# Tidying the tensor-engine helpers and moving the wait on the output store in the ScalarE loop

A Trainium2 kernel in raw Bass, reviewed for correctness before it was run.

## The reference

~~~python
import numpy as np
import jax
import jax.numpy as jnp
def _softmax(x, axis=-1):
    return jax.nn.softmax(x, axis=axis)
def _gelu(x):
    return jax.nn.gelu(x, approximate=True)
def _silu(x):
    return jax.nn.silu(x)
def _sigmoid(x):
    return jax.nn.sigmoid(x)
def _layernorm(x, axis=-1, eps=1e-05):
    m = jnp.mean(x, axis=axis, keepdims=True)
    v = jnp.var(x, axis=axis, keepdims=True)
    return (x - m) / jnp.sqrt(v + eps)
def _scatter_add(tgt, idx, src, axis=0):
    return tgt.at[idx].add(src)
def _segment_sum(src, seg, n):
    return jax.ops.segment_sum(src, seg, n)
kernel_name = 'mk_adj_resnorm_d1_adj_r2_c5ffcf'
def setup_inputs(seed: int=0):
    np.random.seed(seed)
    _w = jnp.asarray
    def _rec_inputs():
        import jax
        import jax.numpy as jnp
        _gk = jax.random.key(seed)
        x = -0.000929 + 1 * jax.random.normal(jax.random.fold_in(_gk, 1), (8192, 64), jnp.float32)
        _w = (1.0 + jnp.arange(8192, dtype=jnp.float32)) ** (-0.5)
        _w = _w / _w.mean()
        _pij = jnp.clip(0.00195312 * _w[:, None] * _w[None, :], 0.0, 1.0)
        _a = jax.random.uniform(jax.random.fold_in(_gk, 2), (8192, 8192)) < _pij
        _a = jnp.logical_or(_a, jnp.eye(8192, dtype=bool))
        _af = _a.astype(jnp.float32)
        _af = _af * jax.random.uniform(jax.random.fold_in(_gk, 3), (8192, 8192), jnp.float32, 0.05, 1)
        adj = _af
        return (x, adj)
    x, adj = _rec_inputs()
    def _L0_gnn_setup():
        import jax, jax.numpy as jnp
        import numpy as np
        P_DROP = 0.1
        key = jax.random.key(seed)
        k1, k2, k3 = jax.random.split(key, 3)
        N, D = (8192, 64)
        x = jax.random.normal(k1, (N, D), dtype=jnp.float32)
        adj = jax.random.uniform(k2, (N, N), dtype=jnp.float32)
        u = jax.random.uniform(k3, (N, D), dtype=jnp.float32)
        return {'x': x, 'adj': adj, 'u': u}
    _L0_gnn_all = _L0_gnn_setup()
    _L0_gnn_in = {k: v for k, v in _L0_gnn_all.items() if k in ('u',)}
    del _L0_gnn_all
    return {'x': x, 'adj': adj, 'L0_gnn_u': _L0_gnn_in['u']}
def reference(x, adj, L0_gnn_u):
    import jax
    import jax.numpy as jnp
    def _L0_gnn_ref(x, adj, u):
        import jax, jax.numpy as jnp
        import numpy as np
        P_DROP = 0.1
        keep = (u >= P_DROP).astype(x.dtype)
        x_drop = x * keep / (1.0 - P_DROP)
        return jnp.matmul(adj, x_drop)
    x = _layernorm(x + _L0_gnn_ref(x, adj, L0_gnn_u), axis=-1)
    return x
_drawn_inputs = setup_inputs
def setup_inputs(seed=0):
    import zlib
    import numpy as np
    out = dict(_drawn_inputs(seed))
    spreads = {}
    factors = {}
    for name, (base, spread) in spreads.items():
        noise = np.random.default_rng([zlib.crc32(name.encode()), seed]).standard_normal(out[name].shape)
        drawn = base * np.exp(spread * noise) if base else spread * noise
        out[name] = jnp.asarray(drawn.astype(out[name].dtype))
    for name, factor in factors.items():
        out[name] = (out[name] * factor).astype(out[name].dtype)
    return out
~~~

## The kernel before

This version passed the check below.

~~~python
from contextlib import ExitStack
import concourse.bass as bass
from concourse import mybir
P = 128
N = 8192
D = 64
ROWS = N // P
HALF = 512
CHUNK = 2 * HALF
CHUNKS = N // CHUNK
CB = CHUNK // P
TB = 4
TILES = ROWS // TB
SLOTS = 8
ROUNDS = CHUNKS * TILES // SLOTS
XPARTS = 4
XB = ROWS // XPARTS
P_DROP = 0.1
EPS = 1e-5
def build(nc, x, adj_tiles, u, out):
    f32 = mybir.dt.float32
    ALU = mybir.AluOpType
    ACT = mybir.ActivationFunctionType
    AX = mybir.AxisListType
    x_rows = x.rearrange("(p b) d -> p (b d)", p=P)
    u_rows = u.rearrange("(p b) d -> p (b d)", p=P)
    out_rows = out.rearrange("(p b) d -> p (b d)", p=P)
    with ExitStack() as ctx:
        def sb(name, shape):
            return ctx.enter_context(nc.sbuf_tensor(name, shape, f32))
        def sem(name):
            return ctx.enter_context(nc.semaphore(name))
        adj_ring = sb("adj_ring", [P, SLOTS, TB, CHUNK])
        x_sb = sb("x_sb", [P, ROWS * D])
        xd = sb("xd", [P, ROWS, D])
        xd_flat = xd[:, :, :].rearrange("p b d -> p (b d)")
        ident = sb("ident", [P, P])
        aggT = sb("aggT", [P, 2, HALF])
        z = sb("z", [P, 2, CB, D])
        y = sb("y", [P, 2, CB, D])
        sq = sb("sq", [P, CB, D])
        row_sum = sb("row_sum", [P, CB])
        sq_sum = sb("sq_sum", [P, CB])
        var = sb("var", [P, CB])
        std = sb("std", [P, CB])
        rstd = sb("rstd", [P, CB])
        acc = [ctx.enter_context(nc.psum_tensor(f"acc{i}", [P, HALF], f32)) for i in range(2)]
        agg = [ctx.enter_context(nc.psum_tensor(f"agg{i}", [P, CB * D], f32)) for i in range(2)]
        x_loaded = [sem(f"x_loaded{i}") for i in range(XPARTS)]
        adj_loaded = [sem(f"adj_loaded{i}") for i in range(SLOTS)]
        tile_used = sem("tile_used")
        mask_ready = sem("mask_ready")
        xd_ready = sem("xd_ready")
        ident_zero = sem("ident_zero")
        ident_ready = sem("ident_ready")
        acc_copied = sem("acc_copied")
        agg_ready = sem("agg_ready")
        dve_step = sem("dve_step")
        squares_ready = sem("squares_ready")
        std_ready = sem("std_ready")
        out_stored = sem("out_stored")
        RESID, SUM, CENTER, SQSUM, VAR, RSTD, SCALE = range(1, 8)
        DVE_STEPS = 7
        block = ctx.enter_context(nc.Block())
        @block.sync
        def _(sp):
            for i in range(XPARTS):
                part = slice(i * XB * D, (i + 1) * XB * D)
                sp.dma_start(xd_flat[:, part], u_rows[:, part]).then_inc(x_loaded[i], 16)
                sp.dma_start(x_sb[:, part], x_rows[:, part]).then_inc(x_loaded[i], 16)
                if i == 0:
                    sp.dma_start(adj_ring[:, 0], adj_tiles[0]).then_inc(adj_loaded[0], 16)
            for s in range(1, SLOTS):
                sp.dma_start(adj_ring[:, s], adj_tiles[s]).then_inc(adj_loaded[s], 16)
            with sp.Fori(1, ROUNDS) as r:
                for s in range(SLOTS):
                    sp.wait_ge(tile_used, (r - 1) * SLOTS + s + 1)
                    sp.dma_start(adj_ring[:, s], adj_tiles[r * SLOTS + s]).then_inc(adj_loaded[s], 16)
        @block.gpsimd
        def _(pool):
            nc.gpsimd.memset(ident[:, :], 0.0).then_inc(ident_zero, 1)
            pool.wait_ge(ident_zero, 1)
            nc.gpsimd.affine_select(out=ident[:, :], in_=ident[:, :], compare_op=ALU.not_equal, fill=1.0,
                                    base=0, pattern=[[-1, P]], channel_multiplier=1).then_inc(ident_ready, 1)
        def multiply(pe, g, bank, first_chunk=False):
            for t in range(TILES):
                pe.wait_ge(adj_loaded[t % SLOTS], (g * (TILES // SLOTS) + t // SLOTS + 1) * 16)
                for b in range(TB):
                    k = t * TB + b
                    if first_chunk and k % XB == 0:
                        pe.wait_ge(xd_ready, k // XB + 1)
                    for h in range(2):
                        last = nc.tensor.matmul(bank[h * D:(h + 1) * D, :], xd[:, k, :],
                                                adj_ring[:, t % SLOTS, b, h * HALF:(h + 1) * HALF],
                                                start=(k == 0), stop=(k == ROWS - 1))
                last.then_inc(tile_used, 1)
                if t == TILES - 1:
                    pass
        def turn_back(pe, g, par):
            pe.wait_ge(acc_copied, g + 1)
            if g is not None:
                pass
            for k in range(HALF // P):
                last = nc.tensor.transpose(agg[par][:, k * P:(k + 1) * P],
                                           aggT[:, par, k * P:(k + 1) * P], ident[:, :])
            last.then_inc(agg_ready, 1)
        @block.tensor
        def _(pe):
            pe.wait_ge(ident_ready, 1)
            pe.wait_ge(xd_ready, XPARTS)
            with pe.Fori(0, CHUNKS // 2) as gg:
                for par in range(2):
                    multiply(pe, gg * 2 + par, acc[par])
                    turn_back(pe, gg * 2 + par, par)
        @block.scalar
        def _(act):
            with act.Fori(0, CHUNKS // 2) as gg:
                for par in range(2):
                    g = gg * 2 + par
                    act.wait_ge(tile_used, (g + 1) * TILES)
                    nc.scalar.copy(aggT[:, par, :], acc[par][:, :]).then_inc(acc_copied, 1)
                    act.wait_ge(out_stored, g * 16)
                    act.wait_ge(dve_step, g * DVE_STEPS + CENTER)
                    nc.scalar.activation(sq[:, :, :], z[:, par], ACT.Square).then_inc(squares_ready, 1)
                    act.wait_ge(dve_step, g * DVE_STEPS + VAR)
                    nc.scalar.activation(std[:, :], var[:, :], ACT.Sqrt).then_inc(std_ready, 1)
                    act.wait_ge(dve_step, g * DVE_STEPS + SCALE)
                    rows = bass.ds(g * (CB * D), CB * D)
                    act.dma_start(out_rows[:, rows], y[:, par].rearrange("p b d -> p (b d)")).then_inc(out_stored, 16)
            act.wait_ge(out_stored, 16 * CHUNKS)
        @block.vector
        def _(dve):
            for i in range(XPARTS):
                part = slice(i * XB * D, (i + 1) * XB * D)
                dve.wait_ge(x_loaded[i], 32)
                nc.vector.tensor_scalar(xd_flat[:, part], xd_flat[:, part], P_DROP, 1.0 / (1.0 - P_DROP),
                                        ALU.is_ge, ALU.mult).then_inc(mask_ready, 1)
                dve.wait_ge(mask_ready, i + 1)
                nc.vector.tensor_tensor(xd_flat[:, part], x_sb[:, part], xd_flat[:, part],
                                        ALU.mult).then_inc(xd_ready, 1)
            with dve.Fori(0, CHUNKS // 2) as gg:
                for par in range(2):
                    g = gg * 2 + par
                    done = g * DVE_STEPS
                    z3 = z[:, par]
                    def over_d(stat):
                        return stat[:, :].unsqueeze(2).to_broadcast([P, CB, D])
                    dve.wait_ge(agg_ready, g + 1)
                    nc.vector.tensor_tensor(z3, agg[par][:, :].rearrange("p (b d) -> p b d", d=D),
                                            x_sb[:, bass.ds(g * (CB * D), CB * D)].rearrange("p (b d) -> p b d", d=D),
                                            ALU.add).then_inc(dve_step, 1)
                    dve.wait_ge(dve_step, done + RESID)
                    nc.vector.tensor_reduce(row_sum[:, :], z3, AX.X, ALU.add).then_inc(dve_step, 1)
                    dve.wait_ge(dve_step, done + SUM)
                    nc.vector.scalar_tensor_tensor(z3, over_d(row_sum), -1.0 / D, z3,
                                                   ALU.mult, ALU.add).then_inc(dve_step, 1)
                    dve.wait_ge(squares_ready, g + 1)
                    nc.vector.tensor_reduce(sq_sum[:, :], sq[:, :, :], AX.X, ALU.add).then_inc(dve_step, 1)
                    dve.wait_ge(dve_step, done + SQSUM)
                    nc.vector.tensor_scalar(var[:, :], sq_sum[:, :], 1.0 / D, EPS,
                                            ALU.mult, ALU.add).then_inc(dve_step, 1)
                    dve.wait_ge(std_ready, g + 1)
                    nc.vector.reciprocal(rstd[:, :], std[:, :]).then_inc(dve_step, 1)
                    dve.wait_ge(dve_step, done + RSTD)
                    nc.vector.tensor_tensor(y[:, par], z3, over_d(rstd), ALU.mult).then_inc(dve_step, 1)
def kernel(x, adj, L0_gnn_u):
    import numpy as np
    import concourse.bacc as bacc
    from concourse.bass_utils import run_bass_kernel_spmd
    f32 = mybir.dt.float32
    adj_tiles = np.asarray(adj).reshape(P, CHUNKS, HALF // P, 2, P, TILES, TB).transpose(1, 5, 4, 6, 3, 2, 0)
    adj_tiles = np.ascontiguousarray(adj_tiles).reshape(CHUNKS * TILES, P, TB, CHUNK)
    nc = bacc.Bacc("TRN2", target_bir_lowering=False, num_devices=1)
    arrays = {"x": np.ascontiguousarray(x), "adj_tiles": adj_tiles, "u": np.ascontiguousarray(L0_gnn_u)}
    args = [nc.dram_tensor(n, a.shape, f32, kind="ExternalInput").ap() for n, a in arrays.items()]
    out = nc.dram_tensor("out", (N, D), f32, kind="ExternalOutput").ap()
    build(nc, *args, out)
    r = run_bass_kernel_spmd(nc, [arrays], core_ids=[0])
    return r.results[0]["out"]
~~~

## The change

The kernel computes dropout, a dense adjacency matmul, a residual add and a layer norm, streaming the adjacency matrix through an eight-slot ring in eight chunks of 1024 output rows. The change removes helper code that no call uses: the `first_chunk` parameter and two empty branches. It also puts the wait for an output store directly behind the store that it concerns, inside the ScalarE loop. That one wait replaces both the wait ahead of the next chunk's squares and the final wait after the loop.

~~~diff
--- before.py
+++ after.py
@@ -81,26 +81,20 @@
             nc.gpsimd.memset(ident[:, :], 0.0).then_inc(ident_zero, 1)
             pool.wait_ge(ident_zero, 1)
             nc.gpsimd.affine_select(out=ident[:, :], in_=ident[:, :], compare_op=ALU.not_equal, fill=1.0,
                                     base=0, pattern=[[-1, P]], channel_multiplier=1).then_inc(ident_ready, 1)
-        def multiply(pe, g, bank, first_chunk=False):
+        def multiply(pe, g, bank):
             for t in range(TILES):
                 pe.wait_ge(adj_loaded[t % SLOTS], (g * (TILES // SLOTS) + t // SLOTS + 1) * 16)
                 for b in range(TB):
                     k = t * TB + b
-                    if first_chunk and k % XB == 0:
-                        pe.wait_ge(xd_ready, k // XB + 1)
                     for h in range(2):
                         last = nc.tensor.matmul(bank[h * D:(h + 1) * D, :], xd[:, k, :],
                                                 adj_ring[:, t % SLOTS, b, h * HALF:(h + 1) * HALF],
                                                 start=(k == 0), stop=(k == ROWS - 1))
                 last.then_inc(tile_used, 1)
-                if t == TILES - 1:
-                    pass
         def turn_back(pe, g, par):
             pe.wait_ge(acc_copied, g + 1)
-            if g is not None:
-                pass
             for k in range(HALF // P):
                 last = nc.tensor.transpose(agg[par][:, k * P:(k + 1) * P],
                                            aggT[:, par, k * P:(k + 1) * P], ident[:, :])
             last.then_inc(agg_ready, 1)
@@ -118,17 +112,16 @@
                 for par in range(2):
                     g = gg * 2 + par
                     act.wait_ge(tile_used, (g + 1) * TILES)
                     nc.scalar.copy(aggT[:, par, :], acc[par][:, :]).then_inc(acc_copied, 1)
-                    act.wait_ge(out_stored, g * 16)
                     act.wait_ge(dve_step, g * DVE_STEPS + CENTER)
                     nc.scalar.activation(sq[:, :, :], z[:, par], ACT.Square).then_inc(squares_ready, 1)
                     act.wait_ge(dve_step, g * DVE_STEPS + VAR)
                     nc.scalar.activation(std[:, :], var[:, :], ACT.Sqrt).then_inc(std_ready, 1)
                     act.wait_ge(dve_step, g * DVE_STEPS + SCALE)
                     rows = bass.ds(g * (CB * D), CB * D)
                     act.dma_start(out_rows[:, rows], y[:, par].rearrange("p b d -> p (b d)")).then_inc(out_stored, 16)
-            act.wait_ge(out_stored, 16 * CHUNKS)
+                    act.wait_ge(out_stored, (g + 1) * 16)
         @block.vector
         def _(dve):
             for i in range(XPARTS):
                 part = slice(i * XB * D, (i + 1) * XB * D)
~~~

## The check

The check is the build for the chip, then a run in the instruction-level simulator with its race detector on. The run must end, and the outputs must be finite and agree with the reference within bounds. The ways it can end:

A. it passes
B. a data race: two accesses to the same memory (SBUF, PSUM or DRAM) that nothing orders, a PSUM bank conflict among them
C. a semaphore race: a wait that different increments can meet, or an increment or clear that is not ordered with a wait and can change what the wait sees
D. deadlock or hang: instructions wait on each other for ever, whether the build finds the cycle, the simulator stops, or the run times out
E. NaN or inf turns up in an output or on the way
F. wrong values: finite, but they differ from the reference by more than the check allows
G. a read of memory that was never written or still holds another tile's data, or an access out of bounds
H. the build refuses the kernel: no space, an operand or instruction that the hardware rules do not allow, or a check of the builder such as low-precision accumulation
I. the chip stops the program with an error

## The review, before the run

**Counts.** `CHUNKS` is 8, `TILES` 16, `ROUNDS` 16. The ScalarE loop runs 4 trips of two chunks, so `g` goes from 0 to 7.

**Store semaphore `out_stored` (the moved line, least trust).**
- Only ScalarE's `act.dma_start(out_rows[:, rows], ...)` increments it, by 16 per chunk.
- The new wait `act.wait_ge(out_stored, (g + 1) * 16)` follows that DMA on the issuing queue and asks for 16, 32, ..., 128. After chunk g exactly 16(g+1) have been issued, so every wait can be met.
- The next store is issued only after the wait. One store is in flight at a time, and no partial count from a second DMA can satisfy the wait.
- The last trip asks for 128, which is what the removed `16 * CHUNKS` asked for, so the kernel still ends after the last store has landed.
- The value is an expression in the loop register, like `(g + 1) * TILES` just above it.

**`y[:, par]` reuse.** The store of chunk g reads it and VectorE writes it again at chunk g+2. That write follows `dve.wait_ge(std_ready, g + 1)`, here g+3. The matching Sqrt is behind chunk g's store wait in ScalarE order. The old code gave the same ordering one step later, so the new edge is at least as strong.

**Deadlock.** The earlier stop delays ScalarE's copy of chunk g+1 until store g lands.
- The store needs only `y`, which was finished at `SCALE`, so it depends on no later work.
- PE may run `multiply` for g+1 meanwhile and then stops at `acc_copied >= g+2`.
- SP stops when the ring is full. ScalarE resumes when the DMA completes, so no cycle forms.

**PSUM.**
- `acc[par]` is overwritten by chunk g+2 only after PE has passed `pe.wait_ge(acc_copied, g + 1)` for chunk g. While ScalarE copies `acc[par]`, PE can only be in the other `acc` bank.
- `agg[par]` is rewritten at g+2 after `acc_copied >= g+3`. That copy follows ScalarE's wait for `SCALE` of g+1, hence VectorE's read of chunk g.
- Each of the four tensors is 512 fp32 wide, one 2 KiB bank.

**SBUF shared by engines.**
- `aggT[:, par]` is rewritten at g+2, after ScalarE saw `CENTER` of g, which needs `agg_ready` from the transposes.
- `sq` is rewritten after `CENTER` of g+1, which follows `SQSUM` of g in VectorE order with waits between them.
- `var` and `std` alternate through `VAR` and `std_ready`; VectorE's waits on `dve_step` cover `row_sum`, `sq_sum` and `rstd`.
- `z[:, par]` is rewritten at g+2; VectorE passed `squares_ready >= g+1` in chunk g, so the Square read is over.
- None of these orderings used the removed wait.

**Removed helper code.**
- The only call is `multiply(pe, gg * 2 + par, acc[par])`. `first_chunk` was always False, so its `xd_ready` waits were never emitted. `pe.wait_ge(xd_ready, XPARTS)` still stands before the loop.
- The branches on `t == TILES - 1` and `g is not None` held only `pass`. The emitted PE stream is unchanged.

**Adjacency ring.** Tile `r * SLOTS + s` is loaded after `tile_used >= (r - 1) * SLOTS + s + 1`. PE waits for `(g*2 + t//8 + 1) * 16`, which reaches 256 at the end against 16 loads of 16 per slot. This is unchanged.

**Shapes, indices, numerics.** No operand, layout, dtype or arithmetic instruction changes. `rows` covers 512 columns per chunk, and 8 × 512 = 4096 = `ROWS * D`, so the output is fully written.

The remaining doubt is a register-valued wait as the last statement of a loop body, which this kernel did not have before. Nothing shown forbids it. The cost is only time: store latency now delays the next accumulator copy.

Chances: A 96%, B 1%, C 1%, D 0.6%, E 0.2%, F 0.4%, G 0.2%, H 0.5%, I 0.1%.

Forecast: A

## The result

The version passed the check.

## Which parts matter

Each of these was run through the same check:

- the change without its part at lines 122 to 122 (from `act.wait_ge(out_stored, g * 16)`) of the kernel before: passed the check
- the change without its part at lines 130 to 130 (from `act.wait_ge(out_stored, 16 * CHUNKS)`) of the kernel before: failed with a data race ("RaceCondition: Single-core race (core 0) / WRITE(y) without proper synchronization with prior op READ(y) that updates out_stored to 16, but this WRITE only waited on out_stored >= 0. The prior op is SDMA packets on HWDGE queue of Activation (qActDynamicHW) engines 0,1,2,3,4,5,6,7,8,9,10,11,12,13,14,15 (#0 on engine 0). / Prior Instruction I-533 : ACT DMACopy out=[dt.float32@out_set:R[Activation_tmp_531][[4096, 128], [1, 512]], R64[Activation_bcreg1_lo:Activation_bcreg1_hi]] in=[dt.float32@y_set:[[1024, 128], [1, 512]], R64[Activation_bcreg1_lo:Activation")

## Why

The risky place is the reuse of `y`. VectorE writes `y[:, par]` and ScalarE's DMA reads it, and the half is written again two chunks later. Before the change, that reuse was guarded by `act.wait_ge(out_stored, g * 16)` ahead of the Square. After it, the guard is `act.wait_ge(out_stored, (g + 1) * 16)` behind the store.

The chain for chunk g is as follows.
- ScalarE issues the store of `y[:, par]`, then waits for 16(g+1), so the store has landed before ScalarE goes on.
- In chunk g+2 ScalarE issues the Sqrt that increments `std_ready` to g+3.
- VectorE reaches `nc.vector.tensor_tensor(y[:, par], z3, over_d(rstd), ALU.mult)` in chunk g+2 only after `dve.wait_ge(std_ready, g + 1)`, which asks for g+3 there.

The write therefore follows the end of the DMA's read. In the old code the wait for store g stood in chunk g+1, which still came before that Sqrt.

The two partial runs and the run of the whole change settle which line carries the order. The check passed with the old wait at line 122 kept beside the new one, and it passed for the whole change without that line, so the old wait is redundant once the new one is present.

With the new wait left out, no wait on `out_stored` remained inside the loop. Only the final wait after the loop was left, and the run failed with a data race. The message names a write to `y` against a DMA's read of `y` that "updates out_stored to 16, but this WRITE only waited on out_stored >= 0".

Each store adds 16, so the update to 16 belongs to the store of g = 0. By the code, the next write to the same half is in g = 2, though the message as printed does not show the trip of the write. The final wait could not help, since it stands after every rewrite of `y`.

That run also shows that the other waits do not cover the DMA. `dve_step >= ... + SCALE` orders the store after the write of `y`; nothing but `out_stored` reports that the read has ended.

The counts are sound. Only the stores that ScalarE issues increment `out_stored`, and a store is issued only after the previous one has been waited for. When the wait for 16(g+1) is entered, exactly 16(g+1) have been issued, so it can be met and only by complete stores. The last trip, g = 7, asks for 128 = `16 * CHUNKS`, so the kernel still waits for its last store.

A small slip would be to keep `g * 16` in the new place (not run). Two stores could then be in flight on one semaphore, so early increments of the later store could stand in for missing ones of the earlier. The last wait would ask for 112, and nothing would wait for the last store.

No cycle arises. Later in ScalarE's order than the wait stands the copy of chunk g+1, which PE awaits in `turn_back`. The store that ScalarE is waiting for needs only `y`, already finished at `SCALE`, and nothing from PE or SP.

The removed helper code emitted nothing. The one call left `first_chunk` False, and the other branches held only `pass`. `pe.wait_ge(xd_ready, XPARTS)` still guards the matmuls. No run isolates this part; the reading of the code and the pass of the whole agree.

The evidence does not settle the cost. ScalarE now sits through each store before it copies the next accumulator, and no timing is shown.

## On a chip

No chip run is shown. The Trainium skill's page on DMA says that only the full increment of 16 means all data has landed, and that two DMAs in flight on one semaphore can pass a wait early; with one store in flight and a wait for its full count, the code meets that rule. How much time the exposed store latency costs on a chip is not shown.

## The review in hindsight

The forecast was right. The deciding step was the `y[:, par]` paragraph, which traced the rewrite through `std_ready` to the Sqrt and from there to "behind chunk g's store wait". The run without the new wait failed on exactly that buffer, which confirms that the review put its least trust in the right semaphore. Its remark that none of the SBUF orderings it lists "used the removed wait" fits too, since the reported race is on `y`, which is not in that list, and the whole change passed.

One statement is inaccurate, though harmless: "While ScalarE copies `acc[par]`, PE can only be in the other `acc` bank." By code order, `multiply` for chunk g is followed at once by `turn_back` for the same chunk, whose first line is `pe.wait_ge(acc_copied, g + 1)`. PE is therefore stopped at that wait during the copy and writes neither `acc` bank. The conclusion, that the copy meets no matmul in its bank, holds more strongly than stated.

The remaining doubt, a register-valued wait as the last statement of a loop body, was closed by the pass, as far as the check reaches.

## What to carry to other kernels

When a wait on a DMA's completion is moved or removed, find the next write to the buffer that the DMA reads and trace every step from that write back to a wait on that DMA's semaphore. A final wait after the loop does not order the rewrites that come before it; the run that kept it and had no wait on `out_stored` inside the loop raced on the buffer. Check also that the wait asks for all that has been issued, since a shared semaphore with two DMAs in flight can reach a smaller value before the earlier one has landed.
